# A change to a kernel

A Trainium2 kernel in raw Bass. Each change is traced through the code before it is run; then its result is given, and at the end why.

## The inputs

From the reference program:

~~~python
kernel_name = 'mk_vit_tower_d1_tok_img1024_r4_8afc2c'
~~~

The reference program's inputs, by name, type and shape:

~~~text
x: float32 [64, 3, 96, 96]
L0_tok_ln1_w: float32 [768]
L0_tok_ln1_b: float32 [768]
L0_tok_lin_w: float32 [768, 256]
L0_tok_lin_b: float32 [256]
L0_tok_ln2_w: float32 [256]
L0_tok_ln2_b: float32 [256]
L0_tok_pos_embedding: float32 [1, 37, 256]
L0_tok_cls_token: float32 [1, 1, 256]
L0_attn_Wq: float32 [256, 256]
L0_attn_bq: float32 [256]
L0_attn_Wk: float32 [256, 256]
L0_attn_bk: float32 [256]
L0_attn_Wv: float32 [256, 256]
L0_attn_bv: float32 [256]
L0_attn_Wo: float32 [256, 256]
L0_attn_bo: float32 [256]
L0_ffn_Wg: float32 [256, 1024]
L0_ffn_bg: float32 [1024]
L0_ffn_Wu: float32 [256, 1024]
L0_ffn_bu: float32 [1024]
L0_ffn_Wd: float32 [1024, 256]
L0_ffn_bd: float32 [256]
L0_ffn_Wq: float32 [256, 512]
L0_ffn_keys: float32 [4, 64, 2, 64]
L0_ffn_down_embed: float32 [1024, 256]
L0_ffn_up_embed: float32 [1024, 256]
~~~

## The kernel

This version passes the check below. Parts that the changes do not touch are left out, as marked.

~~~python
from contextlib import ExitStack
# ... lines 2 to 7 stand in the diff
AX = mybir.AxisListType.X
B, CH, IMG, P = 64, 3, 96, 16
NP_ = (IMG // P) ** 2
S = NP_ + 1
PD = P * P * CH
D = 256
H, DK = 16, 16
G = 3
R = G * S
C = R + 1
NA = -(-B // G)
KP = PD // 128
KD = D // 128
HC = H // KD
HB = H // 4
N = B * S
NB = -(-N // 128)
F = 1024
KF = F // 128
PH, NK, RET = 4, 64, 64
NE = 1024
XR = NE // NK
# ... lines 30 to 32 left out
def late(t, n):
    return not isinstance(t, int) or t >= n
# ... lines 35 to 40 left out
        body(t // 2, t % 2, lambda k, t=t: 0 <= t + k < n)
    with engine.Fori(lo // 2, hi // 2) as j:
        for u in (0, 1):
            body(j, u, lambda k: True)
    for t in range(hi, n + behind):
        body(t // 2, t % 2, lambda k, t=t: 0 <= t + k < n)
def tile_at(j, u, k):
    q = u + k
    return 2 * j + q, j + q // 2, q % 2
def vit_tower(nc, I, out, h1_dram):
    with ExitStack() as ctx:
        def sb(name, shape, dt=F32):
            return ctx.enter_context(nc.sbuf_tensor(name, shape, dt))
        def sem(name):
            return ctx.enter_context(nc.semaphore(name))
        ident = sb("ident", [128, 128])
# ... lines 57 to 63 stand in the diff
        lin_bias = sb("lin_bias", [C, D])
        ln2_w = sb("ln2_w", [C, D])
        pos = sb("pos", [C, D])
        pos_add = sb("pos_add", [C, D])
        wq = sb("wq", [128, KD, D])
        wk = sb("wk", [128, KD, D])
        wv = sb("wv", [128, KD, D])
        wo = sb("wo", [128, KD, D])
        bq = sb("bq", [128, KD])
        bk = sb("bk", [128, KD])
        bv = sb("bv", [C, D])
        bo = sb("bo", [C, D])
        mask_f = sb("mask_f", [4, 2 * C + 2 * HB * C])
        mask_b = sb("mask_b", [4, 2 * C + 2 * HB * C], BF16)
        sum_lhs = sb("sum_lhs", [C + 4, C], BF16)
        eps = sb("eps", [128, 1])
        mhalf = sb("mhalf", [128, 1])
        wg = sb("wg", [128, KD, F])
        wu = sb("wu", [128, KD, F])
        wd = sb("wd", [128, KF, D])
        bg = sb("bg", [128, KF])
        bu = sb("bu", [128, KF])
        bd = sb("bd", [128, D])
# ... lines 87 to 92 stand in the diff
        w_lin = sem("w_lin")
        w_a = sem("w_a")
        w_b = sem("w_b")
        w_b2 = sem("w_b2")
        const_f = sem("const_f")
        const_c = sem("const_c")
        mask_ready = sem("mask_ready")
        mask_moved = sem("mask_moved")
        rep_ready = sem("rep_ready")
# ... lines 102 to 107 stand in the diff
        phase_a_ready = sem("phase_a_ready")
        h1_stored = [sem("h1_stored0"), sem("h1_stored1")]
        h_loaded = [sem("h_loaded0"), sem("h_loaded1")]
        simw_ps = sem("simw_ps")
        simw_ready = sem("simw_ready")
        with ExitStack() as ca:
            def sa(name, shape, dt=F32):
# ... lines 115 to 120 stand in the diff
            st2 = sa("st2", [C, 2, 6])
            st3 = sa("st3", [C, 2, 6])
            mv1 = sa("mv1", [C, 2, 2])
            mv2 = sa("mv2", [C, 2, 2])
# ... lines 125 to 131 stand in the diff
            h = sa("h", [C, 2, D])
            hb = sa("hb", [C, 2, D])
            hn = sa("hn", [C, D])
            hnT = sa("hnT", [128, KD, C])
            qT = sa("qT", [128, KD, C])
            kT = sa("kT", [128, KD, C])
            qTb = sa("qTb", [128, KD, C], BF16)
            kTb = sa("kTb", [128, KD, C], BF16)
            headmask_b = sa("headmask_b", [128, HC, C], BF16)
            q_exp = sa("q_exp", [128, KD, HC, C])
            k_exp = sa("k_exp", [128, KD, HC, C], BF16)
            v_aug = sa("v_aug", [C, 2, H, DK + 1])
            mx = sa("mx", [C, H])
            diag = sa("diag", [C + 4, H, C], BF16)
            pT = sa("pT", [C, H, C])
            rden = sa("rden", [C, H])
            o = sa("o", [C, D])
            oT = sa("oT", [128, KD, C])
            h1 = sa("h1", [C, 2, D])
            ps_x = pa("ps_x", [128, 512])
            ps_y = pa("ps_y", [128, 512])
            ps_l = pa("ps_l", [128, 512])
            ps_o = pa("ps_o", [128, 512])
            ps_s = pa("ps_s", [128, 4, 512])
            x_loaded = [ctx.enter_context(nc.semaphore(f"x_loaded{u}")) for u in (0, 1)]
            st1_ready = sem("st1_ready")
            mv1_ready = sem("mv1_ready")
            st2_ready = sem("st2_ready")
            mv2_ready = sem("mv2_ready")
            st3_ready = sem("st3_ready")
            mv3_ready = sem("mv3_ready")
            ve_ready = [ctx.enter_context(nc.semaphore(f"ve_ready{k}")) for k in range(3)]
            rstd1_ready = sem("rstd1_ready")
            rstd2_ready = sem("rstd2_ready")
# ... lines 166 to 171 stand in the diff
            yn_ready = sem("yn_ready")
            yw_ready = sem("yw_ready")
            h_ready = sem("h_ready")
            hb_ready = sem("hb_ready")
            hn_ready = sem("hn_ready")
            hnT_ps = sem("hnT_ps")
            hnT_ready = sem("hnT_ready")
            k_ps = sem("k_ps")
            q_ps = sem("q_ps")
            kb_ready = sem("kb_ready")
            v_ps = sem("v_ps")
            qk_ready = sem("qk_ready")
            qb_ready = sem("qb_ready")
            kexp_ready = sem("kexp_ready")
            qexp_ready = sem("qexp_ready")
            v_ready = sem("v_ready")
# ... lines 188 to 228 left out
            def _(sp):
                def load_x(t, j, u):
                    if late(t, 2):
# ... lines 232 to 241 left out
                def body(j, u, has):
                    if has(4) and late(tile_at(j, u, 4)[0], 4):
# ... lines 244 to 274 left out
            def _(pool):
# ... lines 276 to 286 left out
                def body(j, u, has):
# ... lines 288 to 291 left out
                    if has(0):
                        t = tile_at(j, u, 0)[0]
                        for half in (0, 1):
                            heads = slice(half * H // 2, (half + 1) * H // 2)
# ... lines 296 to 308 left out
                    if has(1):
                        t, _, u1 = tile_at(j, u, 1)
                        if not late(t, 1):
                            pool.wait_ge(w_a, n_loads_a)
                        pool.wait_ge(h_ready, t + 1)
                        if late(t, 2):
                            pool.wait_ge(h1_ready, t - 1)
                        pool.tensor_tensor(hb[:, u1, :], h[:, u1, :], bo[:, :], ALU.add).then_inc(hb_ready, 1)
                steps(pool, body, NA, 3, 1)
            @block.vector
            def _(dve):
                dve.memset(v_aug[:, :, :, :], 1.0).then_inc(heads_ready, 1)
                def masks():
                    dve.wait_ge(w_lin, n_loads_lin)
                    dve.tensor_copy(ln1_b_rep[:, :, :],
                                    ln1_b[:, :].unsqueeze(2).to_broadcast([128, KP, C])).then_inc(rep_ready, 1)
                    dve.tensor_copy(mask_b[:, :], mask_f[:, :]).then_inc(mask_ready, 1)
                def fold_gain():
# ... lines 327 to 332 stand in the diff
                    dve.wait_ge(bias_ready, 1)
                def positions():
                    dve.wait_ge(w_b, n_loads_rows)
                    dve.tensor_tensor(pos_add[:, :], pos_add[:, :], pos[:, :], ALU.add).then_inc(pos_ready, 1)
                    dve.wait_ge(pos_ready, 1)
                def head_masks():
                    dve.wait_ge(w_a, n_loads_a)
                    dve.tensor_copy(headmask_b[:, :, :],
                                    headmask[:, :].unsqueeze(2).to_broadcast([128, HC, C])).then_inc(heads_ready, 1)
                    dve.wait_ge(heads_ready, 2)
                def aggregate(ready, mv, st, done, t, u):
                    if isinstance(t, int):
                        dve.wait_ge(ready, t + 1)
                    dve.bn_aggr(mv[:, u, :], st[:, u, :]).then_inc(done, 1)
                def normaliser(t, j, u):
                    if not isinstance(t, int):
# ... lines 349 to 364 left out
                def residual(t, j, u):
                    dve.wait_ge(wo_ps, t + 1)
                    dve.wait_ge(hb_ready, t + 1)
                    if late(t, 2):
# ... lines 369 to 374 left out
                    dve.bn_stats(st1[:, u, 0:6], xin[:, u, 0:PD // 2])
                    dve.bn_stats(st1[:, u, 6:12], xin[:, u, PD // 2:PD]).then_inc(st1_ready, 1)
                def norm1(t, j, u):
                    if not late(t, 1):
                        masks()
                    dve.wait_ge(rstd1_ready, t + 1)
                    if late(t, 2):
                        dve.wait_ge(xT_ps, t - 1)
                    dve.tensor_scalar(xn[:, u, :], xin[:, u, :], mv1[:, u, 0:1], rstd[:, 0, u:u + 1],
                                      ALU.subtract, ALU.mult).then_inc(xn_ready, 1)
                    if not late(t, 1):
                        fold_gain()
                def embed(t, j, u):
                    if not late(t, 1):
                        fold_bias()
                    dve.wait_ge(lin_ps, t + 1)
# ... lines 391 to 396 stand in the diff
                                      ALU.subtract, ALU.mult).then_inc(yn_ready, 1)
                def weigh(t, j, u):
                    if not late(t, 1):
                        positions()
                    if not isinstance(t, int):
                        dve.wait_ge(st1_ready, t + 3)
                    dve.wait_ge(yn_ready, t + 1)
                    dve.tensor_tensor(yw[:, :], yn[:, :], ln2_w[:, :], ALU.mult).then_inc(yw_ready, 1)
                def tokens(t, j, u):
                    dve.wait_ge(yw_ready, t + 1)
                    dve.tensor_tensor(h[:, u, :], yw[:, :], pos_add[:, :], ALU.add).then_inc(h_ready, 1)
                    dve.wait_ge(h_ready, t + 1)
                    dve.bn_stats(st3[:, u, :], h[:, u, :]).then_inc(st3_ready, 1)
                def norm3(t, j, u):
                    dve.wait_ge(rstd3_ready, t + 1)
                    dve.tensor_scalar(hn[:, :], h[:, u, :], mv3[:, u, 0:1], rstd[:, 2, u:u + 1],
                                      ALU.subtract, ALU.mult).then_inc(hn_ready, 1)
                def copy_hnT(t, j, u):
                    dve.wait_ge(hnT_ps, t + 1)
                    dve.tensor_copy(hnT[:, :, :],
                                    ps_y[:, 0:KD * C].rearrange("p (k c) -> p k c", k=KD)).then_inc(hnT_ready, 1)
                def expand(t, j, u):
                    if not late(t, 1):
# ... lines 420 to 432 left out
                                              headmask[:, :].unsqueeze(2).to_broadcast([128, HC, C]), ALU.mult)
                    i.then_inc(qexp_ready, 1)
                def body(j, u, has):
                    t1, u1 = tile_at(j, u, 1)[::2]
                    t3, u3 = tile_at(j, u, 3)[::2]
                    if has(1):
                        embed(*tile_at(j, u, 1))
                    if has(-1):
                        normaliser(*tile_at(j, u, -1))
                    if has(1):
                        aggregate(st2_ready, mv2, st2, mv2_ready, t1, u1)
                    if has(-1):
                        normalise(*tile_at(j, u, -1))
                    if has(0):
                        row_max(*tile_at(j, u, 0))
                    if has(1):
# ... lines 449 to 454 stand in the diff
                        aggregate(st1_ready, mv1, st1, mv1_ready, t3, u3)
                    if has(1):
                        tokens(*tile_at(j, u, 1))
                    if has(-1):
                        residual(*tile_at(j, u, -1))
                    if has(0) and not has(1):
                        dve.wait_ge(simw_ps, 1)
                        dve.tensor_copy(simw[:, 0, :], ps_x[:, :])
                        dve.tensor_copy(simw[:, 1, :], ps_y[:, :]).then_inc(simw_ready, 1)
                    if has(1):
                        aggregate(st3_ready, mv3, st3, mv3_ready, t1, u1)
                    if has(3):
                        norm1(*tile_at(j, u, 3))
                    if has(1):
                        norm3(*tile_at(j, u, 1))
# ... lines 470 to 484 stand in the diff
                                   ACT.Copy).then_inc(oT_ready, 1)
                def exp_scores(t, j, u):
                    for b in range(4):
                        act.wait_ge(st_ps, 4 * t + b + 1)
                        i = act.activation(pT[:, b * HB:(b + 1) * HB, :],
                                           ps_s[0:C, b, 0:HB * C].rearrange("p (h q) -> p h q", h=HB),
                                           ACT.Exp, scale=float(DK) ** -0.5)
                    i.then_inc(p_ready, 1)
                def copy_qk(t, j, u):
                    if not late(t, 1):
                        act.wait_ge(w_a, n_loads_a)
                    act.wait_ge(k_ps, t + 1)
                    if late(t, 1):
                        act.wait_ge(qexp_ready, t)
                    for c in range(KD):
                        i = act.activation(kTb[:, c, :], ps_x[:, c * C:(c + 1) * C], ACT.Identity,
                                           bias=bk[:, c:c + 1])
                    i.then_inc(kb_ready, 1)
                    for c in range(KD):
                        act.activation(kT[:, c, :], ps_x[:, c * C:(c + 1) * C], ACT.Identity,
                                       bias=bk[:, c:c + 1])
                    act.wait_ge(q_ps, t + 1)
                    for c in range(KD):
                        i = act.activation(qT[:, c, :], ps_y[:, c * C:(c + 1) * C], ACT.Identity,
                                           bias=bq[:, c:c + 1])
                    i.then_inc(qk_ready, 1)
                    act.wait_ge(qk_ready, t + 1)
                    act.activation(qTb[:, :, :], qT[:, :, :], ACT.Copy).then_inc(qb_ready, 1)
                def body(j, u, has):
                    if has(-1):
                        copy_oT(*tile_at(j, u, -1))
                    if has(2):
# ... lines 517 to 528 stand in the diff
                pe.wait_ge(w_lin, n_loads_lin)
                pe.wait_ge(rep_ready, 1)
                for k in range(KP):
                    i = pe.matmul(ps_o[0:C, 0:D], ln1_b_rep[:, k, :], lin_w[:, k, :], start=k == 0, stop=k == KP - 1)
                i.then_inc(bias_ps, 1)
                def transpose_x(t, j, u):
                    pe.wait_ge(xn_ready, t + 1)
                    if late(t, 2):
                        pe.wait_ge(qk_ready, t - 1)
                    for k in range(KP):
                        dst = ps_x[:, k * C:(k + 1) * C] if k < 4 else ps_y[:, (k - 4) * C:(k - 3) * C]
                        i = pe.transpose(dst, xn[:, u, k * 128:(k + 1) * 128], ident[0:C, 0:C])
                    i.then_inc(xT_ps, 1)
                def transpose_o(t, j, u):
                    pe.wait_ge(o_ready, t + 1)
                    for k in range(KD):
                        i = pe.transpose(ps_o[:, k * C:(k + 1) * C], o[:, k * 128:(k + 1) * 128], ident[0:C, 0:C])
                    i.then_inc(oT_ps, 1)
                def scores_for_max(t, j, u):
                    if not late(t, 1):
# ... lines 549 to 551 left out
                    if late(t, 1):
# ... lines 553 to 571 left out
                def transpose_hn(t, j, u, has_next):
                    if has_next:
                        pe.wait_ge(xT_ready, t + 2)
                    pe.wait_ge(hn_ready, t + 1)
                    for k in range(KD):
                        i = pe.transpose(ps_y[:, k * C:(k + 1) * C], hn[:, k * 128:(k + 1) * 128], ident[0:C, 0:C])
# ... lines 578 to 584 left out
                def project_v(t, j, u):
                    pe.wait_ge(hnT_ready, t + 1)
                    if not late(t, 1):
                        pe.wait_ge(w_a, n_loads_a)
                        pe.wait_ge(bias_ready, 1)
                    if late(t, 2):
# ... lines 591 to 594 left out
                def project(w, ps, m, done):
                    for k in range(KD):
                        i = pe.matmul(ps[:, m * C:(m + 1) * C], w[:, k, m * 128:(m + 1) * 128], hnT[:, k, :],
                                      start=k == 0, stop=k == KD - 1)
                    if m == KD - 1:
                        i.then_inc(done, 1)
                def fold_similarities():
                    pe.wait_ge(w_b2, 16 * len(loads_b))
                    for k, ps in ((0, ps_x), (1, ps_y)):
                        for n in range(2 * PH):
                            i = pe.matmul(ps[:, n * NK:(n + 1) * NK], wqf[:, n, k * 128:(k + 1) * 128],
                                          keys[:, n, :], start=True, stop=True)
                    i.then_inc(simw_ps, 1)
                def linear(t, k):
                    if k == 0:
                        pe.wait_ge(xT_ready, t + 1)
# ... lines 611 to 618 stand in the diff
                    if n == 0:
                        pe.wait_ge(p_ready, t + 1)
                        if has_next:
                            pe.wait_ge(v_ready, t + 2)
                        else:
                            pe.wait_ge(v_ready, t + 1)
                            pe.wait_ge(h1_ready, t)
                    i = pe.matmul(ps_o[0:C, n * (DK + 1):(n + 1) * (DK + 1)], pT[:, n, :],
                                  v_aug[:, u, n, :], start=True, stop=True)
                    if n == H - 1:
                        i.then_inc(pv_ps, 1)
                def body(j, u, has):
                    if has(0):
                        scores_for_max(*tile_at(j, u, 0))
                    if has(-1):
                        transpose_o(*tile_at(j, u, -1))
# ... lines 635 to 649 left out
                    if has(1):
                        project_v(*tile_at(j, u, 1))
                        for m in range(KD):
                            project(wk, ps_x, m, k_ps)
                    for k in range(2, KP):
                        if has(1) and k < 2 + KD:
                            project(wq, ps_y, k - 2, q_ps)
                        if has(2):
                            linear(t2, k)
                        if has(0):
                            for n in range((k - 2) * H // (KP - 2), (k - 1) * H // (KP - 2)):
                                weighted_values(t0, u, n, has(1))
                steps(pe, body, NA, 3, 1)
        with ExitStack() as cb:
            def sbb(name, shape, dt=F32):
                return cb.enter_context(nc.sbuf_tensor(name, shape, dt))
            def pb(name, shape):
                return cb.enter_context(nc.psum_tensor(name, shape, F32))
            hxb = sbb("hxb", [128, 2, D])
            stf = sbb("stf", [128, 2, 6])
            mvf = sbb("mvf", [128, 2, 2])
            vef = sbb("vef", [128, 1])
# ... lines 672 to 677 stand in the diff
            upp = sbb("upp", [128, 2, KF, 128])
            act_a = sbb("act_a", [128, KF, 128])
            hid = sbb("hid", [128, KF, 128])
            de_t = sbb("de_t", [128, NE // 128, 128])
            silu2 = sbb("silu2", [128, NE // 128, 128])
            top = sbb("top", [128, 2, PH, T8])
            grid = sbb("grid", [128, PH, T8, T8])
            best = sbb("best", [128, PH, T8])
            rel = sbb("rel", [128, PH, T8])
            erel = sbb("erel", [128, PH, T8])
            neg_m = sbb("neg_m", [128, PH])
            zsum = sbb("zsum", [128, PH])
            rz = sbb("rz", [128, PH])
            pair = sbb("pair", [128, PH, XR, NK])
            epair = sbb("epair", [128, PH, XR, NK])
            picked = sbb("picked", [128, PH])
            picked_sum = sbb("picked_sum", [128, 1])
            heads_one = sbb("heads_one", [128, 1])
            coef = sbb("coef", [128, 2, NE])
            wT = sbb("wT", [128, NE // 128, 128])
            res = sbb("res", [128, 2, D])
            ps_m = pb("ps_m", [128, 512])
            ps_out = pb("ps_out", [128, 512])
# ... lines 701 to 707 stand in the diff
                     "coef_ready half_ready sum_ready coefT_ps wT_ready out_ps res_ready "
                     "const_ready stored0 stored1").split()
            q = {n: cb.enter_context(nc.semaphore("b_" + n)) for n in names}
            stored = [q["stored0"], q["stored1"]]
            block = cb.enter_context(nc.Block())
            def rows_at(t):
                return N - 128 if isinstance(t, int) and t == NB - 1 else t * 128
            @block.sync
            def _(sp):
                def load_h(t, j, u):
                    if late(t, 2):
                        sp.wait_ge(q["hf_ready"], t - 1)
                        sp.wait_ge(q["hxb_ready"], t - 1)
                    sp.dma_start(hx[:, u, :], h1_dram[bass.ds(rows_at(t), 128), :]).then_inc(h_loaded[u], 16)
                def store(t, j, u):
                    sp.wait_ge(q["res_ready"], t + 1)
# ... lines 724 to 726 left out
                def body(j, u, has):
                    if has(3) and late(tile_at(j, u, 3)[0], 2):
# ... lines 729 to 735 left out
            def _(pool):
                pool.memset(heads_one[:, :], float(PH)).then_inc(q["const_ready"], 1)
                def body(j, u, has):
                    if has(1):
                        t, tj, tu = tile_at(j, u, 1)
                        pool.wait_ge(q["mvf_ready"], t + 1)
                        pool.tensor_tensor(vef[:, :], mvf[:, tu, 1:2], eps[:, :], ALU.add).then_inc(q["vef_ready"], 1)
                        pool.wait_ge(q["vef_ready"], t + 1)
                        pool.tensor_tensor(rstdf[:, tu:tu + 1], vef[:, :], mhalf[:, :],
                                           ALU.pow).then_inc(q["rstdf_ready"], 1)
                        if late(t, 2):
                            pool.wait_ge(q["res_ready"], t - 1)
                        pool.tensor_tensor(hxb[:, tu, :], hx[:, tu, :], bd[:, :], ALU.add).then_inc(q["hxb_ready"], 1)
                steps(pool, body, NB, 2, 1)
            @block.vector
            def _(dve):
                dve.wait_ge(q["const_ready"], 1)
                def stats(t, j, u):
                    dve.wait_ge(h_loaded[u], 16 * (j + 1))
                    if not isinstance(t, int):
                        dve.wait_ge(q["sims_ready"], t)
                    dve.bn_stats(stf[:, u, :], hx[:, u, :]).then_inc(q["stf_ready"], 1)
                def aggregate(t, j, u):
                    if isinstance(t, int):
                        dve.wait_ge(q["stf_ready"], t + 1)
                    dve.bn_aggr(mvf[:, u, :], stf[:, u, :]).then_inc(q["mvf_ready"], 1)
                def norm(t, j, u):
                    dve.wait_ge(q["rstdf_ready"], t + 1)
                    if late(t, 1):
# ... lines 765 to 770 stand in the diff
                    dve.wait_ge(q["e_tanh"], t + 1)
                    dve.scalar_tensor_tensor(silu2[:, :, :].rearrange("p a b -> p (a b)"),
                                             de_t[:, :, :].rearrange("p a b -> p (a b)"), 1.0,
                                             ps_e[:, :, :].rearrange("p a b -> p (a b)"),
                                             ALU.add, ALU.mult).then_inc(q["silu_ready"], 1)
                def top_keys(t, j, u):
                    if isinstance(t, int):
                        dve.wait_ge(q["sims_ready"], t + 1)
                    for p in range(2):
                        for n in range(PH):
                            i = dve.max(top[:, p, n, :], sims[:, u, p, n, :])
                    i.then_inc(q["top_ready"], 1)
                def top_pairs(t, j, u):
                    dve.wait_ge(q["top_ready"], t + 1)
                    dve.tensor_tensor(grid[:, :, :, :],
                                      top[:, 0, :, :].unsqueeze(3).to_broadcast([128, PH, T8, T8]),
                                      top[:, 1, :, :].unsqueeze(2).to_broadcast([128, PH, T8, T8]),
                                      ALU.add).then_inc(q["grid_ready"], 1)
                def best_pairs(t, j, u):
                    for n in range(PH):
                        i = dve.max(best[:, n, :], grid[:, n, :, :].rearrange("p a b -> p (a b)"))
                    i.then_inc(q["best_ready"], 1)
                def relative(t, j, u):
                    dve.wait_ge(q["best_ready"], t + 1)
                    dve.tensor_scalar(neg_m[:, :], best[:, :, 0], -1.0, None, ALU.mult).then_inc(q["negm_ready"], 1)
                    dve.tensor_tensor(rel[:, :, :], best[:, :, :],
                                      best[:, :, 0:1].to_broadcast([128, PH, T8]),
                                      ALU.subtract).then_inc(q["rel_ready"], 1)
# ... lines 799 to 803 left out
                def pair_sums(t, j, u, n):
                    if n == 0:
                        dve.wait_ge(q["grid_ready"], t + 1)
                    dve.tensor_tensor(pair[:, n, :, :],
                                      sims[:, u, 0, n, 0:XR].unsqueeze(2).to_broadcast([128, XR, NK]),
                                      sims[:, u, 1, n, :].unsqueeze(1).to_broadcast([128, XR, NK]),
                                      ALU.add).then_inc(q["pair_ready"], 1)
                def pick(t, j, u, n):
                    dve.wait_ge(q["epair_ready"], PH * t + n + 1)
# ... lines 813 to 816 left out
                def add_heads(t, j, u, n):
                    dve.wait_ge(q["picked_ready"], PH * t + n + 2)
# ... lines 819 to 821 left out
                def rest_of(t, j, u):
                    dve.wait_ge(q["picked_ready"], PH * t + PH)
                    dve.tensor_reduce(picked_sum[:, :], picked[:, :], AX, ALU.add).then_inc(q["sum_ready"], 1)
                def add_rest(t, j, u):
                    dve.wait_ge(q["half_ready"], t + 1)
                    dve.wait_ge(q["sum_ready"], t + 1)
                    dve.scalar_tensor_tensor(coef[:, 1, NE - 1:NE], coef[:, 1, NE - 1:NE], picked_sum[:, 0:1],
                                             heads_one[:, :], ALU.subtract, ALU.add).then_inc(q["coef_ready"], 1)
                def weights(t, j, u):
                    dve.wait_ge(q["coefT_ps"], t + 1)
                    dve.wait_ge(q["silu_ready"], t + 1)
                    if not isinstance(t, int):
                        dve.wait_ge(q["stf_ready"], t + 3)
                    if late(t, 1):
# ... lines 836 to 844 left out
                def mlp_b(t, j, u):
                    dve.wait_ge(q["act_ready"], t + 1)
                    dve.wait_ge(q["up_ready"], t + 1)
                    if late(t, 1):
# ... lines 849 to 851 left out
                def result(t, j, u):
                    dve.wait_ge(q["hxb_ready"], t + 1)
                    dve.wait_ge(q["out_ps"], t + 1)
                    if late(t, 2):
                        dve.wait_ge(stored[u], 16 * j)
                    dve.tensor_tensor(res[:, u, :], ps_out[:, 0:D], hxb[:, u, :], ALU.add).then_inc(q["res_ready"], 1)
                def body(j, u, has):
                    now, nxt, prv = tile_at(j, u, 0), tile_at(j, u, 1), tile_at(j, u, -1)
                    if has(1):
                        stats(*nxt)
                    if has(-1):
                        weights(*prv)
                    if has(1):
                        aggregate(*nxt)
                    if has(0):
                        top_keys(*now)
                    if has(1):
                        norm(*nxt)
                    if has(0):
                        top_pairs(*now)
                        pair_sums(*now, 0)
# ... lines 873 to 878 stand in the diff
                        pair_sums(*now, 3)
                    if has(-1):
                        result(*prv)
                    if has(0):
                        mlp_a(*now)
                        pick(*now, 0)
                        mlp_b(*now)
                        pick(*now, 1)
                        pick(*now, 2)
                        add_heads(*now, 0)
                        pick(*now, 3)
                        rest_of(*now)
                        add_heads(*now, 2)
                        add_rest(*now)
                steps(dve, body, NB, 2, 1)
            @block.scalar
            def _(act):
                def copy_hfT(t, j, u):
# ... lines 897 to 902 stand in the diff
                                   ACT.Copy).then_inc(q["sims_ready"], 1)
                def gates(t, j, u):
                    act.wait_ge(q["gate_ps"], t + 1)
                    for m in range(KF):
                        i = act.activation(gate[:, u, m, :], ps_g[:, m // 4, (m % 4) * 128:(m % 4 + 1) * 128],
                                           ACT.Identity, bias=bg[:, m:m + 1])
                    i.then_inc(q["gate_ready"], 1)
                    act.wait_ge(q["gate_ready"], t + 1)
                    act.activation(gate_t[:, u, :, :], gate[:, u, :, :], ACT.Tanh, scale=0.5).then_inc(q["gate_t_ready"], 1)
                def ups(t, j, u):
                    act.wait_ge(q["up_ps"], t + 1)
                    for m in range(KF):
                        i = act.activation(upp[:, u, m, :], ps_u[:, m // 4, (m % 4) * 128:(m % 4 + 1) * 128],
                                           ACT.Identity, bias=bu[:, m:m + 1])
                    i.then_inc(q["up_ready"], 1)
                def expert_tanh(t, j, u):
                    act.wait_ge(q["e_ps"], t + 1)
                    if late(t, 1):
                        act.wait_ge(q["silu_ready"], t)
                    act.activation(de_t[:, :, :].rearrange("p a b -> p (a b)"),
                                   ps_e[:, :, :].rearrange("p a b -> p (a b)"), ACT.Tanh, scale=0.5).then_inc(q["e_tanh"], 1)
                def exp_best(t, j, u):
                    act.wait_ge(q["rel_ready"], t + 1)
                    act.activation(erel[:, :, :], rel[:, :, :], ACT.Exp).then_inc(q["erel_ready"], 1)
                def shares(t, j, u, n):
                    act.wait_ge(q["negm_ready"], t + 1)
                    act.wait_ge(q["pair_ready"], PH * t + n + 1)
                    act.activation(epair[:, n, :, :], pair[:, n, :, :], ACT.Exp,
                                   bias=neg_m[:, n:n + 1]).then_inc(q["exp_ready"], 1)
                    act.wait_ge(q["exp_ready"], PH * t + n + 1)
                    act.wait_ge(q["rz_ready"], t + 1)
                    act.activation(epair[:, n, :, :], epair[:, n, :, :], ACT.Copy,
# ... lines 935 to 944 stand in the diff
                        copy_sims(*nxt)
                    if has(0):
                        shares(*now, 2)
                    if has(1):
                        expert_tanh(*nxt)
                    if has(0):
                        shares(*now, 3)
                    if has(1):
                        gates(*nxt)
                        ups(*nxt)
                steps(act, body, NB, 2, 1)
            @block.tensor
            def _(pe):
                def transpose_h(t, j, u):
                    pe.wait_ge(q["hf_ready"], t + 1)
                    if late(t, 1):
                        pe.wait_ge(q["sims_ready"], t)
                    for k in range(KD):
                        i = pe.transpose(ps_m[:, k * 128:(k + 1) * 128], hf[:, k * 128:(k + 1) * 128], ident[:, :])
# ... lines 964 to 971 stand in the diff
                        pe.wait_ge(q["silu_ready"], t)
                    by_feature(ps_e, down, q["e_ps"])
                def by_feature(ps, w, done):
                    for m in range(KF):
                        for k in range(KD):
                            i = pe.matmul(ps[:, m // 4, (m % 4) * 128:(m % 4 + 1) * 128],
                                          w[:, k, m * 128:(m + 1) * 128], hfT[:, k, :],
                                          start=k == 0, stop=k == KD - 1)
                    i.then_inc(done, 1)
                def gate_up(t, j, u):
                    if late(t, 2):
                        pe.wait_ge(q["wT_ready"], t - 1)
                    by_feature(ps_g, wg, q["gate_ps"])
                    if late(t, 1):
                        pe.wait_ge(q["up_ready"], t)
                    by_feature(ps_u, wu, q["up_ps"])
                def mlp_out(t, j, u):
                    pe.wait_ge(q["hid_ready"], t + 1)
                    if late(t, 1):
# ... lines 991 to 1009 left out
                def body(j, u, has):
                    now, nxt, prv = tile_at(j, u, 0), tile_at(j, u, 1), tile_at(j, u, -1)
                    if has(-1):
                        mlp_out(*prv)
                    if has(1):
                        transpose_h(*nxt)
                    if has(-1):
                        experts_out(*prv)
                    if has(1):
                        similarities(*nxt)
                        experts(*nxt)
                        gate_up(*nxt)
                    if has(0):
                        transpose_coef(*now, has(1))
                steps(pe, body, NB, 2, 1)
_WEIGHTS = None
def kernel(**inputs):
# ... lines 1027 to 1051 left out
    feeds = {
# ... lines 1053 to 1067 left out
        "wqf": np.ascontiguousarray(a["ffn_Wq"].reshape(D, 2 * PH, RET).transpose(2, 1, 0)),
        "keys": np.ascontiguousarray(a["ffn_keys"].transpose(3, 2, 0, 1).reshape(RET, 2 * PH, NK)),
# ... lines 1070 to 1079 left out
~~~

## The check

Each version is built for the chip and then run in the instruction-level simulator with its race detector on. The run must end, and the outputs must be finite and agree with the reference within bounds. A version can fail by a data race, a semaphore race, a deadlock, NaN or inf, wrong values, a read of memory that it has not written, or a refusal by the build. The simulator fills memory that was never written with NaN and refuses most reads of bytes that still belong to an earlier tile.

## Change 1, to the kernel above

~~~diff
--- before.py
+++ after.py
@@ -2,6 +2,7 @@
 import concourse.bass as bass
 from concourse import mybir
 F32 = mybir.dt.float32
+F32R = mybir.dt.float32r
 BF16 = mybir.dt.bfloat16
 ALU = mybir.AluOpType
 ACT = mybir.ActivationFunctionType
@@ -57,7 +58,6 @@
         nident = sb("nident", [C, C])
         headmask = sb("headmask", [128, HC])
         lin_w = sb("lin_w", [128, KP, D])
-        lin_f = sb("lin_f", [128, KP, D])
         ln1_w = sb("ln1_w", [128, KP])
         ln1_b = sb("ln1_b", [128, KP])
         ln1_b_rep = sb("ln1_b_rep", [128, KP, C])
@@ -87,6 +87,8 @@
         wqf = sb("wqf", [RET, 2 * PH, D])
         keys = sb("keys", [RET, 2 * PH, NK])
         simw = sb("simw", [128, KD, 2 * PH * NK])
+        simw_hi = sb("simw_hi", [128, KD, 2 * PH * NK], F32R)
+        simw_lo = sb("simw_lo", [128, KD, 2 * PH * NK], F32R)
         down = sb("down", [128, KD, NE])
         up = sb("up", [128, NE // 128, D])
         hx = sb("hx", [128, 2, D])
@@ -102,6 +104,9 @@
         bias_ready = sem("bias_ready")
         heads_ready = sem("heads_ready")
         fold_ready = sem("fold_ready")
+        lin_hi_ready = sem("lin_hi_ready")
+        lin_lo_ready = sem("lin_lo_ready")
+        simw_hi_ready = sem("simw_hi_ready")
         bias_ps = sem("bias_ps")
         pos_ready = sem("pos_ready")
         pos_zero = sem("pos_zero")
@@ -115,6 +120,9 @@
                 return ca.enter_context(nc.sbuf_tensor(name, shape, dt))
             def pa(name, shape):
                 return ca.enter_context(nc.psum_tensor(name, shape, F32))
+            lin_f = sa("lin_f", [128, KP, D])
+            lin_hi = sa("lin_hi", [128, KP, D], F32R)
+            lin_lo = sa("lin_lo", [128, KP, D], F32R)
             xin = sa("xin", [C, 2, PD])
             xn = sa("xn", [C, 2, PD])
             st1 = sa("st1", [C, 2, 12])
@@ -125,7 +133,8 @@
             mv3 = sa("mv3", [C, 2, 2])
             ve = sa("ve", [C, 3, 1])
             rstd = sa("rstd", [C, 3, 2])
-            xT = sa("xT", [128, KP, C])
+            xT_hi = sa("xT_hi", [128, KP, C], F32R)
+            xT_lo = sa("xT_lo", [128, KP, C], F32R)
             y = sa("y", [C, D])
             yn = sa("yn", [C, D])
             yw = sa("yw", [C, D])
@@ -166,6 +175,7 @@
             rstd3_ready = sem("rstd3_ready")
             xn_ready = sem("xn_ready")
             xT_ps = sem("xT_ps")
+            xT_hi_ready = sem("xT_hi_ready")
             xT_ready = sem("xT_ready")
             lin_ps = sem("lin_ps")
             y_ready = sem("y_ready")
@@ -327,6 +337,9 @@
                     dve.tensor_tensor(lin_f[:, :, :], lin_w[:, :, :],
                                       ln1_w[:, :].unsqueeze(2).to_broadcast([128, KP, D]),
                                       ALU.mult).then_inc(fold_ready, 1)
+                    dve.wait_ge(lin_hi_ready, 1)
+                    dve.tensor_tensor(lin_lo[:, :, :], lin_f[:, :, :], lin_hi[:, :, :],
+                                      ALU.subtract).then_inc(lin_lo_ready, 1)
                 def fold_bias():
                     dve.wait_ge(bias_ps, 1)
                     dve.tensor_tensor(lin_bias[:, :], ps_o[0:C, 0:D], lin_bias[:, :], ALU.add).then_inc(bias_ready, 1)
@@ -391,6 +404,15 @@
                     dve.tensor_tensor(y[:, :], ps_l[0:C, 0:D], lin_bias[:, :], ALU.add).then_inc(y_ready, 1)
                     dve.wait_ge(y_ready, t + 1)
                     dve.bn_stats(st2[:, u, :], y[:, :]).then_inc(st2_ready, 1)
+                def split_xT(t, j, u):
+                    dve.wait_ge(xT_hi_ready, t + 1)
+                    if late(t, 1):
+                        dve.wait_ge(lin_ps, t)
+                    for ks, ps in ((slice(0, 4), ps_x), (slice(4, KP), ps_y)):
+                        n = ks.stop - ks.start
+                        i = dve.tensor_tensor(xT_lo[:, ks, :], ps[:, 0:n * C].rearrange("p (k c) -> p k c", k=n),
+                                              xT_hi[:, ks, :], ALU.subtract)
+                    i.then_inc(xT_ready, 1)
                 def layer_norm2(t, j, u):
                     dve.wait_ge(rstd2_ready, t + 1)
                     dve.tensor_scalar(yn[:, :], y[:, :], mv2[:, u, 0:1], rstd[:, 1, u:u + 1],
@@ -449,6 +471,8 @@
                         layer_norm2(*tile_at(j, u, 1))
                     if has(3):
                         stats1(*tile_at(j, u, 3))
+                    if has(2):
+                        split_xT(*tile_at(j, u, 2))
                     if has(1):
                         weigh(*tile_at(j, u, 1))
                     if has(3):
@@ -470,15 +494,17 @@
                         copy_hnT(*tile_at(j, u, 1))
                         expand(*tile_at(j, u, 1))
                 steps(dve, body, NA, 3, 1)
+                dve.wait_ge(simw_hi_ready, 1)
+                dve.tensor_tensor(simw_lo[:, :, :], simw[:, :, :], simw_hi[:, :, :], ALU.subtract)
             @block.scalar
             def _(act):
                 def copy_xT(t, j, u):
                     act.wait_ge(xT_ps, t + 1)
                     if late(t, 1):
                         act.wait_ge(lin_ps, t)
-                    act.activation(xT[:, 0:4, :], ps_x[:, 0:4 * C].rearrange("p (k c) -> p k c", k=4), ACT.Copy)
-                    act.activation(xT[:, 4:KP, :], ps_y[:, 0:2 * C].rearrange("p (k c) -> p k c", k=2),
-                                   ACT.Copy).then_inc(xT_ready, 1)
+                    act.activation(xT_hi[:, 0:4, :], ps_x[:, 0:4 * C].rearrange("p (k c) -> p k c", k=4), ACT.Copy)
+                    act.activation(xT_hi[:, 4:KP, :], ps_y[:, 0:2 * C].rearrange("p (k c) -> p k c", k=2),
+                                   ACT.Copy).then_inc(xT_hi_ready, 1)
                 def copy_oT(t, j, u):
                     act.wait_ge(oT_ps, t + 1)
                     act.activation(oT[:, :, :], ps_o[:, 0:KD * C].rearrange("p (k c) -> p k c", k=KD),
@@ -517,12 +543,17 @@
                         copy_xT(*tile_at(j, u, 2))
                     if has(0):
                         exp_scores(*tile_at(j, u, 0))
+                    if has(0) and not has(1):
+                        act.wait_ge(simw_ready, 1)
+                        act.activation(simw_hi[:, :, :], simw[:, :, :], ACT.Copy).then_inc(simw_hi_ready, 1)
                     if has(1):
                         copy_qk(*tile_at(j, u, 1))
                 for dst, src in loads_lin:
                     act.dma_start(dst, src).then_inc(w_lin, 16)
                 for dst, src in loads_a:
                     act.dma_start(dst, src).then_inc(w_a, 16)
+                act.wait_ge(fold_ready, 1)
+                act.activation(lin_hi[:, :, :], lin_f[:, :, :], ACT.Copy).then_inc(lin_hi_ready, 1)
                 steps(act, body, NA, 3, 1)
             @block.tensor
             def _(pe):
@@ -611,8 +642,10 @@
                         if late(t, 1):
                             pe.wait_ge(y_ready, t)
                         else:
-                            pe.wait_ge(fold_ready, 1)
-                    i = pe.matmul(ps_l[0:C, 0:D], xT[:, k, :], lin_f[:, k, :], start=k == 0, stop=k == KP - 1)
+                            pe.wait_ge(lin_lo_ready, 1)
+                    pe.matmul(ps_l[0:C, 0:D], xT_hi[:, k, :], lin_lo[:, k, :], start=k == 0, stop=False)
+                    pe.matmul(ps_l[0:C, 0:D], xT_hi[:, k, :], lin_hi[:, k, :], start=False, stop=False)
+                    i = pe.matmul(ps_l[0:C, 0:D], xT_lo[:, k, :], lin_hi[:, k, :], start=False, stop=k == KP - 1)
                     if k == KP - 1:
                         i.then_inc(lin_ps, 1)
                 def weighted_values(t, u, n, has_next):
@@ -672,6 +705,8 @@
             rstdf = sbb("rstdf", [128, 2])
             hf = sbb("hf", [128, D])
             hfT = sbb("hfT", [128, KD, 128])
+            hfT_hi = sbb("hfT_hi", [128, KD, 128], F32R)
+            hfT_lo = sbb("hfT_lo", [128, KD, 128], F32R)
             sims = sbb("sims", [128, 2, 2, PH, NK])
             gate = sbb("gate", [128, 2, KF, 128])
             gate_t = sbb("gate_t", [128, 2, KF, 128])
@@ -701,7 +736,7 @@
             ps_e = pb("ps_e", [128, 2, 512])
             ps_g = pb("ps_g", [128, 2, 512])
             ps_u = pb("ps_u", [128, 2, 512])
-            names = ("stf_ready mvf_ready vef_ready rstdf_ready hf_ready hxb_ready hfT_ps hfT_ready "
+            names = ("stf_ready mvf_ready vef_ready rstdf_ready hf_ready hxb_ready hfT_ps hfT_ready hi_ready lo_ready "
                      "sim_ps sims_ready e_ps e_tanh gate_ps up_ps gate_ready gate_t_ready up_ready "
                      "silu_ready top_ready grid_ready best_ready rel_ready negm_ready erel_ready z_ready "
                      "rz_ready pair_ready exp_ready epair_ready picked_ready act_ready hid_ready "
@@ -765,6 +800,12 @@
                         dve.wait_ge(q["hfT_ps"], t)
                     dve.tensor_scalar(hf[:, :], hx[:, u, :], mvf[:, u, 0:1], rstdf[:, u:u + 1],
                                       ALU.subtract, ALU.mult).then_inc(q["hf_ready"], 1)
+                def split_hfT(t, j, u):
+                    dve.wait_ge(q["hi_ready"], t + 1)
+                    if late(t, 1):
+                        dve.wait_ge(q["sim_ps"], t)
+                    dve.tensor_tensor(hfT_lo[:, :, :], hfT[:, :, :], hfT_hi[:, :, :],
+                                      ALU.subtract).then_inc(q["lo_ready"], 1)
                 def expert_silu(t, j, u):
                     if late(t, 1):
                         dve.wait_ge(q["wT_ready"], t)
@@ -873,6 +914,9 @@
                         best_pairs(*now)
                         relative(*now)
                         pair_sums(*now, 1)
+                    if has(1):
+                        split_hfT(*nxt)
+                    if has(0):
                         normaliser(*now)
                         expert_silu(*now)
                         pair_sums(*now, 2)
@@ -897,6 +941,8 @@
                     act.wait_ge(q["hfT_ps"], t + 1)
                     act.activation(hfT[:, :, :], ps_m[:, 0:D].rearrange("p (k c) -> p k c", k=KD),
                                    ACT.Copy).then_inc(q["hfT_ready"], 1)
+                    act.activation(hfT_hi[:, :, :], ps_m[:, 0:D].rearrange("p (k c) -> p k c", k=KD),
+                                   ACT.Copy).then_inc(q["hi_ready"], 1)
                 def copy_sims(t, j, u):
                     act.wait_ge(q["sim_ps"], t + 1)
                     act.activation(sims[:, u, :, :, :].rearrange("p a b c -> p (a b c)"), ps_m[:, :],
@@ -935,10 +981,11 @@
                                    scale=rz[:, n:n + 1]).then_inc(q["epair_ready"], 1)
                 def body(j, u, has):
                     now, nxt = tile_at(j, u, 0), tile_at(j, u, 1)
+                    if has(0):
+                        exp_best(*now)
                     if has(1):
                         copy_hfT(*nxt)
                     if has(0):
-                        exp_best(*now)
                         shares(*now, 0)
                         shares(*now, 1)
                     if has(1):
@@ -964,8 +1011,11 @@
                     i.then_inc(q["hfT_ps"], 1)
                 def similarities(t, j, u):
                     pe.wait_ge(q["hfT_ready"], t + 1)
+                    pe.wait_ge(q["lo_ready"], t + 1)
                     for k in range(KD):
-                        i = pe.matmul(ps_m[:, :], hfT[:, k, :], simw[:, k, :], start=k == 0, stop=k == KD - 1)
+                        pe.matmul(ps_m[:, :], hfT_hi[:, k, :], simw_lo[:, k, :], start=k == 0, stop=False)
+                        pe.matmul(ps_m[:, :], hfT_hi[:, k, :], simw_hi[:, k, :], start=False, stop=False)
+                        i = pe.matmul(ps_m[:, :], hfT_lo[:, k, :], simw_hi[:, k, :], start=False, stop=k == KD - 1)
                     i.then_inc(q["sim_ps"], 1)
                 def experts(t, j, u):
                     if late(t, 1):
~~~

### Trace

1. The hunks, in order.
   - `F32R` is defined.
   - `lin_f` moves from the outer stack to `ca`; `lin_hi`, `lin_lo` join it.
   - `simw_hi`, `simw_lo` (F32R, [128, 2, 512]) are global.
   - New semaphores: `lin_hi_ready`, `lin_lo_ready`, `simw_hi_ready`, `xT_hi_ready`, `hi_ready`, `lo_ready`.
   - `xT` becomes `xT_hi`/`xT_lo`.
   - `fold_gain` gains a subtract, `split_xT` is added, and the vector stream ends with `simw_lo`.
   - ACT writes `xT_hi`, `simw_hi`, `lin_hi`.
   - `linear` and `similarities` become three matmuls per k.
   - Phase B gets `hfT_hi`/`hfT_lo`, `split_hfT`, a second ACT copy, and `exp_best` ahead of `copy_hfT`.

2. Sizes: S=37, C=112, KP=6, KD=2, NA=22, N=2368, NB=19. The outer tensors total about 97.8 kB per partition, with 8192 B of new `simw` halves and 6144 B of `lin_f` gone. Phase A adds about 77.7 kB (18432 B for the three `lin` tensors). Phase B adds about 100.3 kB, so the peak is about 198.1 kB. The Trainium skill gives about 208 KiB usable; the margin is over 14 kB. PSUM is unchanged. Six extra semaphores are few against the 256 on the core, of which some are reserved.

3. Start of phase A: can ACT's new `act.wait_ge(fold_ready, 1)` hang? ACT issues `loads_lin` and `loads_a` first. `steps` begins at t=-3, where DVE runs `norm1` for tile 0, then `fold_gain`. `norm1` needs `rstd1_ready`, and `masks()` needs `w_lin`, whose loads are already issued. Formerly ACT's first wait was `xT_ps`, which also depends on `xn_ready` from that `norm1`. So ACT is needed by nothing earlier. ACT writes `lin_hi`, DVE passes `lin_hi_ready`, writes `lin_lo` and goes on. No cycle.

4. Is `lin_f` visible to DVE's own subtract? `fold_ready` rises when the multiply completes, ACT waits on it, and DVE waits on ACT's increment, so the read-after-write goes through semaphores. PE's `pe.wait_ge(lin_lo_ready, 1)` replaces `fold_ready` and covers `lin_lo` directly and `lin_hi` transitively.

5. `split_xT`, first trip t=-2 (tile 0): PE transposes into `ps_x` (4·112=448 columns) and `ps_y` (224). ACT copies to `xT_hi` and sets `xT_hi_ready` to 1 on its second copy; ACT is strict FIFO, so the first is finished too. DVE waits for 1, subtracts slices 0:4 and 4:6, and the last operation raises `xT_ready` to 1. Each subtract has one PSUM and one SBUF input, so the limit of one PSUM tensor input on VectorE holds.

6. Could PE overwrite `ps_x`/`ps_y` while DVE still reads? `transpose_hn` for tile t waits `xT_ready` ≥ t+2, which now means DVE has finished tile t+1. `project(wk, ps_x, ...)` comes later in PE order. ACT's next reader of `ps_x`, `copy_qk`, waits `k_ps`, which lies behind the same wait. No bank collision follows.

7. Reuse of the halves, middle trip t=10 (tile 12): ACT waits `lin_ps` ≥ 12, so tile 11's matmuls are done. Those waited `xT_ready` ≥ 12, so DVE's read of `xT_hi` for tile 11 is done too. DVE also waits `lin_ps` ≥ 12 before writing `xT_lo`.

8. Deadlock at that step? DVE reaches `split_xT` after embed, normaliser, row_max, layer_norm2 and stats1. `transpose_x(12)` needs `xn_ready` 13 from `norm1(12)` at DVE step 9, and `qk_ready` 11 from ACT's step 9. ACT's `copy_oT(9)`, ahead of `copy_xT(12)`, needs `transpose_o(9)`, whose `o_ready` comes from `normalise(9)`, earlier on DVE. PE's lines 635 to 649 are left out; `transpose_x` must precede `transpose_hn` there, since that waits for its result. What DVE does after the split (`tokens`, `norm3`) feeds only `transpose_hn` and later.

9. `linear`: `start=k == 0` only on the first of eighteen matmuls, `stop` on the last. Matmuls interleaved between them write `ps_y` and `ps_o`, different banks, so no `first_mm` clears `ps_l` midway. The three terms hi·lo, hi·hi and lo·hi omit only lo·lo.

10. End of phase A, t=21: `has(0) and not has(1)`. DVE copies `ps_x`, `ps_y` into `simw`; ACT, after `exp_scores(21)`, waits `simw_ready`. Does PE's fold need ACT later? Its printed wait is `w_b2`; `weighted_values(21)` then needs `p_ready` 22, already given, and `h1_ready` 21 from `residual(20)`, which DVE runs before the copy. ACT then proceeds to `copy_oT(21)`. DVE's tail waits `simw_hi_ready`. No cycle. At steps 20 and 21 `has(2)` is false, so no split touches the folded banks.

11. `simw_lo` has no increment: is it safe for phase B? DVE is FIFO, and it later increments `lo_ready`, which PE awaits before reading `simw_lo`. `simw_hi` precedes ACT's `hfT_ready` likewise. Both first reads are covered even without relying on the block boundary.

12. Phase B `split_hfT`, first trip t=-1: ACT writes `hfT`, then `hfT_hi` from `ps_m`, raising `hi_ready` to 1. DVE subtracts SBUF from SBUF; `hfT` is the earlier FIFO write. PE waits both `hfT_ready` and `lo_ready` before overwriting `ps_m`, so ACT's second PSUM read has finished.

13. Middle trip t=8: `exp_best(8)` first on ACT needs `rel_ready` 9, from `relative(8)`, ahead of the split on DVE; nothing DVE does up to there needs ACT's step 8. `copy_hfT(9)` needs `hf_ready` 10 from `norm(9)`, also earlier. PE's `experts_out(7)` needs `wT_ready` 8 from `weights(7)`, earlier again. `experts(9)` needs `silu_ready` 9, from `expert_silu(8)` after the split, but PE's transposes precede that. Last trip t=18 has no nxt, so both sides skip it.

14. Overwrites: `hfT_hi` for tile 9 waits `hfT_ps` 10; PE issued that after tile 8's similarity matmuls, which complete in program order and had waited `lo_ready` 9. DVE's `hfT_lo` waits `sim_ps` ≥ 9. `erel`, written earlier in ACT order, is guarded by `rel_ready`, behind the previous DVE normaliser in FIFO order.

15. Dtype legality: every F32R matmul operand is written by ACT or DVE as F32R, both operands match, and outputs stay fp32 within one bank (256 and 512 columns). The Trainium skill names float32r matmuls but does not give their rounding. If hi is rounded, lo carries the remainder; if it is not, lo is near zero. In the first case the sum stays near fp32.

16. Weighing: no race, cycle or uninitialised read appears. The riskiest new access is DVE's read of `ps_x`/`ps_y` in `split_xT`, closed by PE's waits on `xT_ready`: `pe.wait_ge(xT_ready, t + 1)` in `linear` and, from tile 1 on, also `pe.wait_ge(xT_ready, t + 2)`. Residual doubt lies in builder rules for F32R and in the precision of near-tied top keys. The forecast is a pass.

Verdict before the run: it passes the check (chance of passing: 80 in 100).

### Result

The version passed the check.

## Why change 1 passed

A near version deadlocked:

~~~text
DeadlockException: Deadlock detected!
simulate(): machine quiescent with 22 timeline(s) still parked — deadlock:
  Core 0: DVE waits for ACT, ACT waits for PE, PE waits for DVE.
  The program has branches, so an instruction said to be still to come may never run.
  Core 0: DVE is stuck at I-1020 (TensorTensor, kernel.py:489): simw_hi_ready (Sem114) is 0 and must be >= 1. ACT I-1333 (
~~~

From that version to this one:

~~~diff
--- before.py
+++ after.py
@@ -486,6 +486,4 @@
                         dve.tensor_copy(simw[:, 0, :], ps_x[:, :])
                         dve.tensor_copy(simw[:, 1, :], ps_y[:, :]).then_inc(simw_ready, 1)
-                        dve.wait_ge(simw_hi_ready, 1)
-                        dve.tensor_tensor(simw_lo[:, :, :], simw[:, :, :], simw_hi[:, :, :], ALU.subtract)
                     if has(1):
                         aggregate(st3_ready, mv3, st3, mv3_ready, t1, u1)
@@ -497,4 +495,6 @@
                         expand(*tile_at(j, u, 1))
                 steps(dve, body, NA, 3, 1)
+                dve.wait_ge(simw_hi_ready, 1)
+                dve.tensor_tensor(simw_lo[:, :, :], simw[:, :, :], simw_hi[:, :, :], ALU.subtract)
             @block.scalar
             def _(act):
@@ -544,4 +544,7 @@
                     if has(0):
                         exp_scores(*tile_at(j, u, 0))
+                    if has(0) and not has(1):
+                        act.wait_ge(simw_ready, 1)
+                        act.activation(simw_hi[:, :, :], simw[:, :, :], ACT.Copy).then_inc(simw_hi_ready, 1)
                     if has(1):
                         copy_qk(*tile_at(j, u, 1))
@@ -553,6 +556,4 @@
                 act.activation(lin_hi[:, :, :], lin_f[:, :, :], ACT.Copy).then_inc(lin_hi_ready, 1)
                 steps(act, body, NA, 3, 1)
-                act.wait_ge(simw_ready, 1)
-                act.activation(simw_hi[:, :, :], simw[:, :, :], ACT.Copy).then_inc(simw_hi_ready, 1)
             @block.tensor
             def _(pe):
~~~

The easiest place to break is the end of phase A, where DVE and ACT each wait for the other over `simw`. It holds because `dve.wait_ge(simw_hi_ready, 1)` stands after `steps(dve, body, NA, 3, 1)`, so DVE first runs its trailing trip with `normalise(21)`.

In the near version that wait stood in DVE's trip 21, right after the `simw` copies, while ACT wrote `simw_hi` only after its own `steps`. ACT's trailing `copy_oT(21)` waits `act.wait_ge(oT_ps, t + 1)`, PE's `transpose_o(21)` waits `pe.wait_ge(o_ready, t + 1)`, and that comes from DVE's trip 22, behind the parked wait (`normalise` is not printed; its place in `body` is).

The message names this ring, DVE to ACT to PE to DVE, with `simw_hi_ready` at 0. ACT's and PE's exact waits are cut off, so `oT_ps` and `o_ready` are likely.

The rule comes from the code: an engine runs its stream in order, so a wait may not stand ahead of work that its producer needs. Here ACT's copy also moved into trip 21, after `exp_scores`. By the printed order either move alone would open the ring (not run).

On a chip. No chip run of this version is shown, and a pass in the simulator leaves that open.

The trace in hindsight. The forecast was right. Step 10 decided it: it put ACT's `simw_hi` copy before `copy_oT(21)` and DVE's wait in the tail. It did not say that `normalise(21)` precedes that tail, which by the printed order would open the ring by itself.

One false number, in step 2: "Phase B adds about 100.3 kB". The printed shapes give 100116 B if `T8` is 8 (its definition is left out), so the shapes sum to a peak of 197916 B, not "about 198.1 kB"; the margin is still over 14 kB, and the conclusion stands.

Step 13 calls t=18 the last trip; by `range(hi, n + behind)` a trailing trip t=19 follows, which has no nxt either, so its conclusion stands. Step 9 names only `ps_y` and `ps_o` for the interleaved matmuls: `linear` for k 0 and 1 must stand in the left-out lines, ahead of `project(wk, ps_x, m, k_ps)`, so `ps_x` is written in between too. That is another bank than `ps_l`, but the bank that `project_v` writes is not printed.

Steps 8 and 10 rest partly on left-out PE lines, where the order and the place of the fold are not printed. Step 15 guessed at F32R rounding. The pass settles the build doubt of step 16, and its accuracy doubt for the simulator only. Step 16 named `split_xT` as riskiest; the near version broke at `simw` instead.

To carry over. When a cross-engine wait is added in one of the last trips of a software pipeline, list what its producer must still finish first, including the trailing trips. Check that none of that work needs an instruction queued behind the new wait.
